# A change to a kernel

A Trainium2 kernel in raw Bass. Each change is traced through the code before it is run; then its result is given, and at the end why.

## The kernel

This version passes the check below. Parts that the changes do not touch are left out, as marked.

~~~python
import concourse.bass as bass
from concourse import mybir
from contextlib import ExitStack
# ... lines 4 to 9 stand in the diff
P = 128
def build(nc, x, ctxT, ctx, w_cq, w_c, w_q, b3, wlT, b_l, wr, br, w1, b1, w2, b2, out):
    N, D = x.shape
    Q = ctx.shape[0]
    E, _, F = w1.shape
    T = N // P
    QT = -(-Q // P)
    QF = Q // P
    QTAIL = Q - QF * P
    QP = QT * P
    FC = F // P
    CH = 512
    NCH = -(-Q // CH)
    GR = 2 * CH
    NG = -(-Q // GR)
    TW = GR // P
    TAILP = QP - (NG - 1) * GR
# ... lines 27 to 32 stand in the diff
    def tiles(e):
        return range(e * TW, min((e + 1) * TW, QT))
    es = ExitStack()
    with es:
        def sb(name, shape, dt=F32):
# ... lines 38 to 51 stand in the diff
        S = sb("S", [P, Q])
        Pf = sb("Pf", [P, 3, GR])
        Phl = sb("Phl", [P, 3, 2, GR], F16)
# ... lines 55 to 60 stand in the diff
        st = sb("st", [P, T, 6])
        rstd = sb("rstd", [P, T])
        sc1 = sb("sc1", [P, T])
        sc2 = sb("sc2", [P, T])
        mxp = sb("mxp", [P, NG])
        mx = sb("mx", [P, T])
        negb = sb("negb", [P, T])
# ... lines 68 to 70 left out
        otmp = sb("otmp", [P, D])
# ... lines 72 to 75 left out
        wl = sb("wl", [P, 4, D])
        blr = sb("blr", [1, D])
        Mrow = sb("Mrow", [P, T])
        m1 = sb("m1", [P, 1])
        m2 = sb("m2", [1, 1])
        nM = sb("nM", [P, 1])
        eb = sb("eb", [P, T])
        es1 = sb("es1", [P, 1])
        Bi = sb("Bi", [P, 1])
        q2c = sb("q2c", [P, 1])
# ... lines 86 to 104 stand in the diff
        psO = es.enter_context(nc.psum_tensor("psO", [P, CH], F32))
# ... lines 106 to 111 stand in the diff
        qtail_landed = sem("qtail_landed")
        late_landed = sem("late_landed")
        w1_landed = sem("w1_landed")
        w2_landed = sem("w2_landed")
        out_landed = sem("out_landed")
        consts_ready = sem("consts_ready")
        tail_zeroed = sem("tail_zeroed")
# ... lines 119 to 123 left out
        qTh_ready = sem("qTh_ready")
        qTl_ready = sem("qTl_ready")
# ... lines 126 to 134 left out
        high_done = sem("high_done")
        low_done = sem("low_done")
        low_pool_done = sem("low_pool_done")
        pv_done = sem("pv_done")
        o_small = sem("o_small")
        o_out = sem("o_out")
        post_pe = sem("post_pe")
# ... lines 142 to 152 stand in the diff
            j0, j1 = n * 8, min(n * 8 + 8, QT)
            return stageN[:, j0 * D:j1 * D].rearrange("p (j d) -> p j d", d=D), j0, j1
        LOW_POOL = (3,)
        LOW_DVE = [e for e in range(NG) if e not in LOW_POOL]
        def wait_low(eng, t, e):
            if e in LOW_POOL:
                eng.wait_ge(low_pool_done, t * len(LOW_POOL) + LOW_POOL.index(e) + 1)
            else:
                eng.wait_ge(low_done, t * len(LOW_DVE) + LOW_DVE.index(e) + 1)
        def piece(e):
            n, w = len(tiles(e)), cols(e, GR)[1] - e * GR
            buf = Phl[:, e % 3, :, :] if e < NG - 1 else Ptail[:, :, :]
            return (buf.rearrange("p a w -> p (a w)"), buf[:, 0, 0:w], buf[:, 1, 0:w],
                    PT[:, 2 * e * TW:2 * e * TW + 2 * n, :])
        @block.sync
        def _(sp):
            sp.dma_start(x_sb[:, :, :], x.rearrange("(t p) d -> p t d", p=P)).then_inc(x_landed, 16)
            for n in range(NG):
                a, b = cols(n, GR)
                sp.dma_start(stageT[:, a:b], ctxT[:, a:b]).then_inc(qT_landed[n], 16)
            for n in range(NG):
                j0, j1 = n * 8, min(n * 8 + 8, QF)
                sp.dma_start(stageN[:, j0 * D:j1 * D].rearrange("p (j d) -> p j d", d=D),
                             ctx[j0 * P:j1 * P, :].rearrange("(j p) d -> p j d", p=P)).then_inc(qn_landed[n], 16)
# ... lines 177 to 188 stand in the diff
                    sp.wait_ge(pv_done, (t - 1) * NG + e + 1)
                else:
                    sp.wait_ge(qn_ready, e + 1)
                src, _, _, dst = piece(e)
                sp.dma_start_transpose(dst, src).then_inc(pT_landed[e], 16)
# ... lines 194 to 204 stand in the diff
            nc.gpsimd.memset(ones[:, :], 1.0).then_inc(consts_ready, 1)
            pool.wait_ge(consts_ready, 2)
            nc.gpsimd.affine_select(out=idf[:, :], in_=idf[:, :], compare_op=ALU.not_equal, fill=1.0, base=0,
# ... lines 208 to 215 stand in the diff
                nc.gpsimd.tensor_tensor(qTl[:, a:b], stageT[:, a:b], qTh[:, a:b],
                                        ALU.subtract).then_inc(qTl_pool_ready, 1)
            for n in range(NG):
                pool.wait_ge(qnh_ready, n + 1)
# ... lines 220 to 231 stand in the diff
                act.dma_start(vecs[:, i:i + 1], v.rearrange("(p o) -> p o", o=1)).then_inc(small_landed, 16)
            act.dma_start(b3s[:, :], b3.rearrange("(p o) -> p o", o=1)).then_inc(small_landed, 16)
# ... lines 234 to 241 stand in the diff
                a, b = cols(n, GR)
                act.wait_ge(qT_landed[n], 16)
                nc.scalar.copy(qTh[:, a:b], stageT[:, a:b]).then_inc(qTh_ready, 1)
            for n in range(NG):
                act.wait_ge(qn_landed[n], 16)
                if n == NG - 1:
                    act.wait_ge(qtail_landed, 16)
                src, j0, j1 = ctx_rows(n)
                nc.scalar.copy(qn[:, j0:j1, 0, :], src).then_inc(qnh_ready, 1)
            def exp_piece(t, e):
# ... lines 252 to 256 left out
                elif not isinstance(t, int):
                    wait_low(act, t - 1, (NG - 1, 4, 5)[e])
                nc.scalar.activation(Pf[:, e % 3, 0:b - a], S[:, a:b], ACT.Exp, bias=negb[:, bass.ds(t, 1)],
                                     accum_out=Lp[:, bass.ds(t * NG + e, 1)]).then_inc(exp_done, 1)
            def high(t, e, has_prev):
                act.wait_ge(exp_done, t * NG + e + 1)
                if e == NG - 1 and has_prev:
# ... lines 264 to 269 stand in the diff
                    act.wait_ge(pT_landed[e + 3], 16 * t)
                _, hi, _, _ = piece(e)
                nc.scalar.copy(hi, Pf[:, e % 3, 0:hi.shape[1]]).then_inc(high_done, 1)
            def step(t, has_prev):
                for e in range(NG):
                    exp_piece(t, e)
                    high(t, e, has_prev)
            step(0, False)
            with act.Fori(1, T) as t:
                step(t, True)
            act.wait_ge(post_dve, 3)
            nc.scalar.activation(eb[:, :], Mrow[:, :], ACT.Exp, bias=nM[:, :],
# ... lines 282 to 296 stand in the diff
            def link(ins):
                chain[0] += 1
                ins.then_inc(dve_chain, 1)
                dve.wait_ge(dve_chain, chain[0])
            def layernorm(src, dst, done, sqrt_sem, sqrt_at, ready_sem):
                for t in range(T):
                    last = nc.vector.bn_stats(out=st[:, t, :], in_=src[:, t, :])
                link(last)
                for t in range(T):
                    last = nc.vector.bn_aggr(out=mv[:, t, :], in_=st[:, t, :])
                link(last)
                nc.vector.tensor_scalar(sc2[:, :], mv[:, :, 1], EPS, None, ALU.add).then_inc(ready_sem, 1)
                dve.wait_ge(sqrt_sem, sqrt_at)
                link(nc.vector.reciprocal(rstd[:, :], sc1[:, :]))
                link(nc.vector.tensor_tensor(sc1[:, :], rstd[:, :], rstd[:, :], ALU.mult))
                link(nc.vector.tensor_tensor(sc1[:, :], sc1[:, :], sc2[:, :], ALU.mult))
                link(nc.vector.tensor_scalar(sc1[:, :], sc1[:, :], -0.5, 1.5, ALU.mult, ALU.add))
                link(nc.vector.tensor_tensor(rstd[:, :], rstd[:, :], sc1[:, :], ALU.mult))
                for t in range(T):
                    nc.vector.tensor_scalar(dst[:, t, :], src[:, t, :], mv[:, t, 0:1], rstd[:, t:t + 1],
                                            ALU.subtract, ALU.mult).then_inc(done, 1)
            dve.wait_ge(x_landed, 16)
            layernorm(x_sb, c_sb, c_ready, sqrt_ready, 1, var_ready)
            dve.wait_ge(small_landed, 16 * NSMALL)
            link(nc.vector.tensor_scalar(vecs16[:, :], vecs[:, 0:2], GS, None, ALU.mult))
            nc.vector.tensor_copy(b3r[:, :], b3s[:, :].broadcast_to([3, T])).then_inc(g_ready, 1)
            for h in range(2):
                a, b = h * CH, (h + 1) * CH
                dve.wait_ge(cT_in_psum, h + 1)
                nc.vector.tensor_copy(cT[:, a:b], psT[h][:, :])
                link(nc.vector.tensor_scalar(g32[:, a:b], psT[h][:, :], vecs16[:, 0:1], vecs16[:, 1:2],
                                             ALU.mult, ALU.add))
                link(nc.vector.tensor_copy(gh[:, a:b], g32[:, a:b]))
                nc.vector.tensor_tensor(gl[:, a:b], g32[:, a:b], gh[:, a:b], ALU.subtract).then_inc(g_ready, 1)
            def low_qT(n):
                a, b = cols(n, GR)
                dve.wait_ge(qTh_ready, n + 1)
                nc.vector.tensor_tensor(qTl[:, a:b], stageT[:, a:b], qTh[:, a:b],
                                        ALU.subtract).then_inc(qTl_ready, 1)
            def scores(u, n, has_prev):
                a, b = cols(n, GR)
                dve.wait_ge(scores_in_psum, u * NG + n + 1)
                if has_prev:
# ... lines 340 to 342 left out
                nc.vector.tensor_scalar(out=S[:, a:b], in0=psS[n % 3][:, 0:b - a], scalar1=1.0 / GS, scalar2=None,
                                        op0=ALU.mult, op1=ALU.max,
                                        accum_out=mxp[:, n:n + 1]).then_inc(scores_out, 1)
            def row_max(u):
                dve.wait_ge(scores_out, (u + 1) * NG)
                nc.vector.tensor_reduce(out=mx[:, bass.ds(u, 1)], in_=mxp[:, :], axis=AX.X,
                                        op=ALU.max).then_inc(max_parts, 1)
                dve.wait_ge(max_parts, u + 1)
                nc.vector.tensor_scalar(negb[:, bass.ds(u, 1)], mx[:, bass.ds(u, 1)], -1.0, LIFT,
                                        ALU.mult, ALU.add).then_inc(negb_ready, 1)
            def low(t, e):
# ... lines 354 to 357 left out
                nc.vector.tensor_tensor(lo, Pf[:, e % 3, 0:hi.shape[1]], hi, ALU.subtract).then_inc(low_done, 1)
            def attended(t, odd):
                nc.vector.tensor_reduce(out=Ls[:, :], in_=Lp[:, bass.ds(t * NG, NG)], axis=AX.X,
                                        op=ALU.add).then_inc(o_small, 1)
# ... lines 362 to 365 left out
                nc.vector.tensor_scalar(otmp[:, :], psA[odd][:, 0:D], Li[:, :], None, ALU.mult).then_inc(o_small, 1)
                dve.wait_ge(o_small, 3 * t + 3)
                nc.vector.scalar_tensor_tensor(out=a_sb[:, bass.ts(t, D)], in0=psA[odd][:, D:2 * D], scalar=Li[:, :],
                                               in1=otmp[:, :], op0=ALU.mult, op1=ALU.add).then_inc(o_out, 1)
            def step(t, odd, has_prev, has_next):
                for e in range(NG):
                    if e == LAG and has_prev:
# ... lines 373 to 385 left out
            step(0, 0, False, True)
            with dve.Fori(1, T - 2, 2) as t:
                step(t, 1, True, True)
                step(t + 1, 0, True, True)
            step(T - 1, 1, True, False)
            attended(T - 1, 1)
            dve.wait_ge(post_pe, 1)
            link(nc.vector.tensor_tensor(Mrow[:, :], mx[:, :], psS[0][:, 0:T], ALU.add))
            nc.vector.tensor_reduce(out=m1[:, :], in_=Mrow[:, :], axis=AX.X, op=ALU.max).then_inc(post_dve, 1)
            dve.wait_ge(post_pe, 2)
            nc.vector.tensor_reduce(out=m2[:, :], in_=psS[1][0:1, 0:P], axis=AX.X, op=ALU.max).then_inc(post_dve, 1)
            dve.wait_ge(post_pe, 3)
            nc.vector.tensor_scalar(nM[:, :], psS[0][:, CH:CH + 1], -1.0, None, ALU.mult).then_inc(post_dve, 1)
            dve.wait_ge(post_pe, 4)
            link(nc.vector.reciprocal(Bi[:, :], psS[1][:, CH:CH + 1]))
            link(nc.vector.tensor_tensor(q2c[:, :], psO[:, 0:1], Bi[:, :], ALU.mult))
            dve.wait_ge(late_landed, 16 * NLATE)
            nc.vector.scalar_tensor_tensor(out=wc2[:, :], in0=wl[:, 3, :], scalar=q2c[:, :], in1=wl[:, 0, :],
                                           op0=ALU.mult, op1=ALU.add).then_inc(post_dve, 1)
            for h in range(2):
                a, b = h * CH, (h + 1) * CH
# ... lines 407 to 417 stand in the diff
                nc.vector.tensor_copy(x2T[:, h * CH:(h + 1) * CH], psT[h][:, :]).then_inc(post_dve, 1)
            dve.wait_ge(post_pe, 11)
            link(nc.vector.tensor_copy(rsc[:, :, :], psO[:, 0:T * E].rearrange("p (t e) -> p t e", e=E)))
# ... lines 421 to 446 stand in the diff
            for t in range(T):
                pe.wait_ge(c_ready, t + 1)
                last = nc.tensor.transpose(psT[t // 4][:, (t % 4) * P:(t % 4 + 1) * P], c_sb[:, t, :], idf[:, :])
                if t % 4 == 3:
                    last.then_inc(cT_in_psum, 1)
            def scores(u, c, has_prev):
                a, b = cols(c, CH)
                n = c // 2
                if c % 2 == 0:
                    if n >= 3:
                        pe.wait_ge(scores_out, u * NG + n - 2)
                    elif has_prev and n == 0:
                        pe.wait_ge(scores_out, u * NG)
                dst = psS[n % 3][:, (c % 2) * CH:(c % 2) * CH + b - a]
                g_h, g_l = gh[:, bass.ts(u, P)], gl[:, bass.ts(u, P)]
                nc.tensor.matmul(dst, g_h, qTh[:, a:b], start=True, stop=False)
                nc.tensor.matmul(dst, g_h, qTl[:, a:b], start=False, stop=False)
                last = nc.tensor.matmul(dst, g_l, qTh[:, a:b], start=False, stop=True)
                if c % 2 == 1 or c == NCH - 1:
                    last.then_inc(scores_in_psum, 1)
            def weighted(t, odd, e, has_prev):
                pe.wait_ge(pT_landed[e], 16 * (t + 1))
                if not has_prev:
                    pe.wait_ge(qn_ready, e + 1)
                if has_prev and e == 0 and (not isinstance(t, int) or t > 1):
                    pe.wait_ge(o_out, t - 1)
                n = len(tiles(e))
                for i, j in enumerate(tiles(e)):
                    nc.tensor.matmul(psA[odd][:, 0:2 * D], PT[:, 2 * e * TW + i, :],
                                     qn[:, j, :, :].rearrange("p a d -> p (a d)"),
                                     start=(j == 0), stop=False, skip_group_check=True)
                    last = nc.tensor.matmul(psA[odd][:, 0:D], PT[:, 2 * e * TW + n + i, :], qn[:, j, 0, :],
                                            start=False, stop=(j == QT - 1), skip_group_check=True)
                last.then_inc(pv_done, 1)
            def step(t, odd, has_prev, has_next):
                for e in range(NG):
# ... lines 483 to 485 left out
                    if e >= LAG:
                        weighted(t, odd, e - LAG, has_prev)
                    elif has_prev:
                        weighted(t - 1, 1 - odd, NG - LAG + e, True)
            pe.wait_ge(g_ready, 3)
            for c in range(NCH):
                if c % 2 == 0 and c // 2 in DVE_LOW:
                    pe.wait_ge(qTl_ready, DVE_LOW.index(c // 2) + 1)
                elif c % 2 == 0:
                    pe.wait_ge(qTl_pool_ready, POOL_LOW.index(c // 2) + 1)
                scores(0, c, False)
            step(0, 0, False, True)
            pe.wait_ge(qn_ready, NG)
            with pe.Fori(1, T - 2, 2) as t:
                step(t, 1, True, True)
                step(t + 1, 0, True, True)
            step(T - 1, 1, True, False)
# ... lines 503 to 505 left out
            nc.tensor.matmul(psS[0][:, 0:T], ones[0:3, :], b3r[:, :], start=True, stop=False, skip_group_check=True)
            for t in range(T):
                last = nc.tensor.matmul(psS[0][:, t:t + 1], cT[:, t * P:(t + 1) * P], vecs[:, 2:3],
                                        start=False, stop=(t == T - 1), skip_group_check=True)
            last.then_inc(post_pe, 1)
            pe.wait_ge(post_dve, 1)
            nc.tensor.transpose(psS[1][0:1, 0:P], m1[:, :], idf[:, :]).then_inc(post_pe, 1)
            pe.wait_ge(post_dve, 2)
            nc.tensor.matmul(psS[0][:, CH:CH + 1], ones[0:1, :], m2[:, :], start=True, stop=True).then_inc(post_pe, 1)
            pe.wait_ge(post_act, 1)
            pe.wait_ge(o_out, T)
            for t in range(T):
                nc.tensor.matmul(psO[:, 0:1], c_sb[:, t, :], eb[:, t:t + 1], start=(t == 0), stop=(t == T - 1))
            nc.tensor.matmul(psS[1][:, CH:CH + 1], ones[:, :], es1[:, :], start=True, stop=True).then_inc(post_pe, 1)
            for t in range(T):
                last = nc.tensor.transpose(psT[t // 4][:, (t % 4) * P:(t % 4 + 1) * P], a_sb[:, t * D:(t + 1) * D],
                                           idf[:, :])
                if t % 4 == 3:
                    last.then_inc(post_pe, 1)
            for h in range(2):
                pe.wait_ge(post_dve, 4 + h + 1)
                for j in range(4):
                    t = 4 * h + j
                    dst = psS[h][:, j * D:(j + 1) * D]
                    r = slice(t * P, (t + 1) * P)
                    nc.tensor.matmul(dst, ones[0:1, :], blr[:, :], start=True, stop=False)
                    nc.tensor.matmul(dst, cT[:, r], wc2[:, :], start=False, stop=False)
                    nc.tensor.matmul(dst, aT[:, r], wl[:, 1, :], start=False, stop=False)
                    last = nc.tensor.matmul(dst, caT[:, r], wl[:, 2, :], start=False, stop=True)
                last.then_inc(post_pe, 1)
            base = 7
            for t in range(T):
                pe.wait_ge(post_dve, base + t + 1)
                last = nc.tensor.transpose(psT[t // 4][:, (t % 4) * P:(t % 4 + 1) * P], x2n[:, t, :], idf[:, :])
                if t % 4 == 3:
                    last.then_inc(post_pe, 1)
            pe.wait_ge(post_dve, base + T + 2)
            for t in range(T):
                dst = psO[:, t * E:(t + 1) * E]
# ... lines 545 to 576 stand in the diff
    from concourse import mybir as _mybir
    from concourse.bass_utils import run_bass_kernel_spmd as _run
    a = {k: _np.asarray(v) for k, v in inputs.items()}
    arrays = {
        "in_x": a["x"][0],
        "in_ctxT": a["ctx_1024"][0].T,
        "in_ctx": a["ctx_1024"][0],
        "in_w_cq": a["L0_xattn_w_cq"],
        "in_w_c": a["L0_xattn_w_c"],
        "in_w_q": a["L0_xattn_w_q"],
        "in_b3": _np.stack([a["L0_xattn_b_cq"], a["L0_xattn_b_c"], a["L0_xattn_b_q"]]),
        "in_wlT": a["L0_xattn_W_l"].T,
        "in_b_l": a["L0_xattn_b_l"],
# ... lines 590 to 596 stand in the diff
    arrays = {k: _np.ascontiguousarray(v) for k, v in arrays.items()}
    nc = _bacc.Bacc("TRN2", target_bir_lowering=False, num_devices=1)
    args = [nc.dram_tensor(k, v.shape, _mybir.dt.from_np(v.dtype), kind="ExternalInput").ap()
            for k, v in arrays.items()]
    args.append(nc.dram_tensor("out_x", arrays["in_x"].shape, _mybir.dt.float32, kind="ExternalOutput").ap())
    build(nc, *args)
    r = _run(nc, [arrays], core_ids=[0])
    return r.results[0]["out_x"][None]
~~~

## The check

Each version is built for the chip and then run in the instruction-level simulator with its race detector on. The run must end, and the outputs must be finite and agree with the reference within bounds. A version can fail by a data race, a semaphore race, a deadlock, NaN or inf, wrong values, a read of memory that it has not written, or a refusal by the build. The simulator fills memory that was never written with NaN and refuses most reads of bytes that still belong to an earlier tile.

## Change 1, to the kernel above

~~~diff
--- before.py
+++ after.py
@@ -4,6 +4,7 @@
 import math
 F32 = mybir.dt.float32
 F16 = mybir.dt.float16
+I32 = mybir.dt.int32
 ACT = mybir.ActivationFunctionType
 ALU = mybir.AluOpType
 AX = mybir.AxisListType
@@ -27,6 +28,12 @@
     GS = 16.0
     LIFT = 14 * math.log(2.0)
     EPS = 1e-5
+    NB = T + E - 1
+    ROUTE_CONSTS = 17
+    ROW = 2 * D + 1
+    NOWHERE = 1 << 20
+    RING = 3
+    XRE = E * F + (F + D) + (F + D) // 2
     LAG = 4
     def cols(k, size):
         return k * size, min((k + 1) * size, Q)
@@ -38,14 +45,13 @@
             return es.enter_context(nc.sbuf_tensor(name, shape, dt))
         def sem(name):
             return es.enter_context(nc.semaphore(name))
-        x_sb = sb("x_sb", [P, T, D])
         c_sb = sb("c_sb", [P, T, D])
         cT = sb("cT", [P, N])
-        g32 = sb("g32", [P, N])
         gh = sb("gh", [P, N], F16)
         gl = sb("gl", [P, N], F16)
         stageT = sb("stageT", [P, Q])
-        w2f = sb("w2f", [P, E * FC * D])
+        w1p = sb("w1p", [P, 2, E * F], F16)
+        w2p = sb("w2p", [P, 2, E * F], F16)
         qTh = sb("qTh", [P, Q], F16)
         qTl = sb("qTl", [P, Q], F16)
         qn = sb("qn", [P, QT, 2, D], F16)
@@ -55,6 +61,7 @@
         Ptail = sb("Ptail", [P, 2, TAILP], F16)
         PT = sb("PT", [P, 2 * QT, P], F16)
         a_sb = sb("a_sb", [P, N])
+        g32 = a_sb
         idf = sb("idf", [P, P])
         ones = sb("ones", [P, P])
         mv = sb("mv", [P, T, 2])
@@ -86,19 +93,50 @@
         wc2 = sb("wc2", [P, D])
         wrs = sb("wrs", [P, E])
         brs = sb("brs", [1, E])
-        rsc = sb("rsc", [P, T, E])
-        rmx = sb("rmx", [P, T])
+        stageN = PT[:, :, :].rearrange("p j c -> p (j c)").bitcast(F32)
+        x_re = stageT[:, XRE:XRE + N].rearrange("p (t d) -> p t d", d=D)
+        b12 = stageT[:, XRE + N:XRE + N + (F + D) // 2].bitcast(F16)
+        pick = stageT[:, E * F:E * F + E * P // 2].bitcast(F16).rearrange("p (e w) -> p e w", w=P)
+        before = sb("before", [P, P], F16)
+        ones16 = sb("ones16", [P, P], F16)
         iota_e = sb("iota_e", [P, E])
-        cand = sb("cand", [P, T, E])
-        oneh = sb("oneh", [P, T, E])
-        b1s = sb("b1s", [P, E, FC])
-        b2s = sb("b2s", [1, E, D])
+        ints = sb("ints", [P, NB * E], I32)
+        kedge = sb("kedge", [P, E, T])
+        slot_no = sb("slot_no", [P, NB, E])
+        tri = sb("tri", [P, E, E])
+        token = sb("token", [P, T], I32)
+        ids = sb("ids", [P, RING], I32)
+        aT, caT = S[:, 0:N], S[:, N:2 * N]
+        at = [0]
+        def carve(n, dt=F32):
+            at[0] += n
+            return S[:, at[0] - n:at[0]].bitcast(dt) if dt != F32 else S[:, at[0] - n:at[0]]
+        xblk = carve(RING * D).rearrange("p (r d) -> p r d", d=D)
+        rest = carve(NB * (D + 1)).rearrange("p (b w) -> p b w", w=D + 1)
+        hf = carve(RING * F).rearrange("p (r f) -> p r f", f=F)
+        more = carve(E * T).rearrange("p (a b) -> p a b", b=T)
+        rank = carve(T * E).rearrange("p (a b) -> p a b", b=E)
+        rsc = carve(T * E).rearrange("p (a b) -> p a b", b=E)
+        cand = carve(T * E).rearrange("p (a b) -> p a b", b=E)
+        past = carve(NB * E).rearrange("p (a b) -> p a b", b=E)
+        oneh = carve(T * E // 2, F16).rearrange("p (a b) -> p a b", b=E)
+        nblk, sblk, eblk = carve(E), carve(E), carve(E)
+        posf, rmx, bexpf = carve(T), carve(T), carve(NB)
+        pos, bexp = carve(T, I32), carve(NB, I32)
+        empty = Phl[:, 2, :, :].rearrange("p a w -> p (a w)").bitcast(F32)[:, 0:ROW]
+        Pc = Phl[:, :, :, :].rearrange("p r a w -> p (r a w)")
+        hp = Pc[:, 0:RING * 2 * F].rearrange("p (r a f) -> p r a f", r=RING, a=2)
+        xTp = Pc[:, RING * 2 * F:RING * 2 * F + RING * 2 * P].rearrange("p (r a w) -> p r a w", r=RING, a=2)
+        pay = Pf[:, :, :].rearrange("p r w -> p (r w)")[:, 0:T * ROW].rearrange("p (t w) -> p t w", w=ROW)
+        x2n = pay[:, :, 0:D]
+        x1 = pay[:, :, D:2 * D]
         stageN = PT[:, :, :].rearrange("p j c -> p (j c)").bitcast(F32)
-        aT, caT = S[:, 0:N], S[:, N:2 * N]
-        hT = S[:, 2 * N:2 * N + 2 * FC * CH].rearrange("p (a f n) -> p a f n", a=2, f=FC)
-        x1 = Pf[:, 0, :].rearrange("p (t d) -> p t d", d=D)
-        x2n = Pf[:, 1, :].rearrange("p (t d) -> p t d", d=D)
-        x2T = Pf[:, 2, :]
+        x2T = stageN[:, 0:N]
+        yf = stageT[:, 0:RING * D].rearrange("p (r d) -> p r d", d=D)
+        yt = stageT[:, RING * D:2 * RING * D].rearrange("p (r d) -> p r d", d=D)
+        x_sb = Pf[:, 0, :].rearrange("p (t d) -> p t d", d=D)
+        b12f = stageT[0:40, E * F:E * F + F + D]
+        b12t = stageT[0:40, E * F + F + D:E * F + F + D + (F + D) // 2].bitcast(F16)
         psS = [es.enter_context(nc.psum_tensor(f"psS{i}", [P, GR], F32)) for i in range(3)]
         psX = es.enter_context(nc.psum_tensor("psX", [P, CH], F32))
         psT = [psS[2][:, 0:CH], psS[2][:, CH:GR], psX]
@@ -106,6 +144,7 @@
         psA = [psO, psX]
         bankS = [psS[0][:, 0:CH], psS[0][:, CH:GR], psS[1][:, 0:CH], psS[1][:, CH:GR]]
         x_landed = sem("x_landed")
+        x_re_landed = sem("x_re_landed")
         small_landed = sem("small_landed")
         qT_landed = [sem(f"qT_landed{n}") for n in range(NG)]
         qn_landed = [sem(f"qn_landed{n}") for n in range(NG)]
@@ -142,11 +181,36 @@
         post_dve = sem("post_dve")
         post_act = sem("post_act")
         dve_chain = sem("dve_chain")
+        route_consts = sem("route_consts")
+        w_high = sem("w_high")
+        w_low = sem("w_low")
+        b12_landed = sem("b12_landed")
+        b12_ready = sem("b12_ready")
+        empty_ready = sem("empty_ready")
+        slots_emptied = sem("slots_emptied")
+        tokens_ready = sem("tokens_ready")
+        route_ready = sem("route_ready")
+        experts_ready = sem("experts_ready")
+        pos_ready = sem("pos_ready")
+        rows_sent = sem("rows_sent")
+        x_blk_landed = [sem(f"x_blk_landed{i}") for i in range(RING)]
+        rest_landed = sem("rest_landed")
+        xT_in_psum = sem("xT_in_psum")
+        xT_high = sem("xT_high")
+        xT_low = sem("xT_low")
         h_in_psum = sem("h_in_psum")
         gelu_done = sem("gelu_done")
+        h_high = sem("h_high")
+        h_low = sem("h_low")
         y_in_psum = sem("y_in_psum")
-        y_added = sem("y_added")
+        y_part = sem("y_part")
+        y_ready = sem("y_ready")
+        y_landed = [sem(f"y_landed{i}") for i in range(RING)]
+        xs = nc.dram_tensor("rows_by_expert", [NB * P, ROW], F32).ap()
         block = es.enter_context(nc.Block())
+        psH = [psS[i][:, 0:CH] for i in range(RING)]
+        psY = [psS[i][:, CH:CH + 2 * D] for i in range(RING)]
+        psXT = [psX, psO, psX]
         POOL_LOW = (3, 5)
         DVE_LOW = [n for n in range(NG) if n not in POOL_LOW]
         def ctx_rows(n):
@@ -177,12 +241,17 @@
             sp.wait_ge(tail_zeroed, 1)
             sp.dma_start(stageN[0:QTAIL, QF * D:QT * D], ctx[QF * P:Q, :]).then_inc(qtail_landed, 16)
             sp.dma_start(wl[:, :, :], wlT.rearrange("(k p) o -> p k o", p=P)).then_inc(late_landed, 16)
+            sp.wait_ge(empty_ready, 2)
+            sp.dma_start(xs.rearrange("(k p) w -> p k w", p=P),
+                         empty[:, :].unsqueeze(1).broadcast_to([P, NB, ROW])).then_inc(slots_emptied, 16)
             sp.wait_ge(qTl_ready, len(DVE_LOW))
             sp.wait_ge(qTl_pool_ready, len(POOL_LOW))
             sp.dma_start(stageT[:, 0:E * F].rearrange("p (e f) -> p e f", f=F),
                          w1.rearrange("e h f -> h e f")).then_inc(w1_landed, 16)
-            sp.dma_start(w2f[:, :].rearrange("p (e k d) -> p e k d", k=FC, d=D),
-                         w2.rearrange("e (k p) d -> p e k d", p=P)).then_inc(w2_landed, 16)
+            sp.dma_start(x_re, x.rearrange("(t p) d -> p t d", p=P)).then_inc(x_re_landed, 16)
+            for r in (0, 32):
+                sp.dma_start(b12f[r:r + E, 0:F], b1).then_inc(b12_landed, 16)
+                sp.dma_start(b12f[r:r + E, F:F + D], b2).then_inc(b12_landed, 16)
             def transpose(t, e, has_prev):
                 wait_low(sp, t, e)
                 if has_prev:
@@ -194,11 +263,22 @@
             for t in range(T):
                 for e in range(NG):
                     transpose(t, e, t > 0)
-            sp.wait_ge(y_added, 2 * E * 4 + 1)
-            sp.dma_start(out.rearrange("(t p) d -> p t d", p=P), x1[:, :, :]).then_inc(out_landed, 16)
-            sp.wait_ge(out_landed, 16)
+                if t == T // 2 - 1:
+                    sp.wait_ge(w_low, T // 2)
+                    sp.dma_start(stageT[:, 0:E * F].rearrange("p (e k d) -> p e k d", k=FC, d=D),
+                                 w2.rearrange("e (k p) d -> p e k d", p=P)).then_inc(w2_landed, 16)
+            sp.wait_ge(rows_sent, 16 * T)
+            for i in range(RING):
+                sp.dma_start(xblk[:, i, :], xs[i * P:(i + 1) * P, 0:D]).then_inc(x_blk_landed[i], 16)
+            sp.dma_start(rest[:, :, :],
+                         xs.rearrange("(b p) w -> p b w", p=P)[:, :, D:ROW]).then_inc(rest_landed, 16)
+            with sp.Fori(0, NB // RING - 1) as k:
+                for i in range(RING):
+                    sp.wait_ge(xT_in_psum, k * RING + i + 1)
+                    sp.dma_start(xblk[:, i, :],
+                                 xs[bass.ds((k * RING + RING + i) * P, P), 0:D]).then_inc(x_blk_landed[i], 16)
         NSMALL = 6
-        NLATE = 4
+        NLATE = 2
         @block.gpsimd
         def _(pool):
             nc.gpsimd.memset(idf[:, :], 0.0).then_inc(consts_ready, 1)
@@ -208,8 +288,10 @@
                                     pattern=[[-1, P]], channel_multiplier=1).then_inc(consts_ready, 1)
             nc.gpsimd.memset(stageN[:, QF * D:QT * D], 0.0).then_inc(tail_zeroed, 1)
             nc.gpsimd.memset(Ptail[:, :, :], 0.0).then_inc(consts_ready, 1)
-            for e in range(E):
-                nc.gpsimd.memset(iota_e[:, e:e + 1], float(e)).then_inc(consts_ready, 1)
+            nc.gpsimd.memset(empty[:, :], 0.0).then_inc(empty_ready, 1)
+            pool.wait_ge(empty_ready, 1)
+            nc.gpsimd.iota(empty[:, 2 * D:ROW].bitcast(I32), pattern=[[0, 1]], base=NOWHERE,
+                           channel_multiplier=0).then_inc(empty_ready, 1)
             for n in POOL_LOW:
                 a, b = cols(n, GR)
                 pool.wait_ge(qTh_ready, n + 1)
@@ -220,12 +302,69 @@
                 src, j0, j1 = ctx_rows(n)
                 nc.gpsimd.tensor_tensor(qn[:, j0:j1, 1, :], src, qn[:, j0:j1, 0, :],
                                         ALU.subtract).then_inc(qn_ready, 1)
-            with pool.Fori(0, T) as t:
+            step = [0]
+            def then(ins):
+                step[0] += 1
+                ins.then_inc(route_consts, 1)
+                pool.wait_ge(route_consts, step[0])
+            def numbers(dst, n, pattern, base=0):
+                then(nc.gpsimd.iota(ints[:, 0:n], pattern=pattern, base=base, channel_multiplier=0))
+                then(nc.gpsimd.tensor_copy(dst, ints[:, 0:n]))
+            numbers(iota_e[:, :], E, [[1, E]])
+            numbers(kedge[:, :, :].rearrange("p e k -> p (e k)"), E * T, [[0, E], [P, T]])
+            numbers(slot_no[:, :, :].rearrange("p b e -> p (b e)"), NB * E, [[1, NB], [0, E]])
+            then(nc.gpsimd.memset(tri[:, :, :], 1.0))
+            then(nc.gpsimd.affine_select(out=tri[:, :, :], in_=tri[:, :, :], compare_op=ALU.is_gt, fill=0.0, base=0,
+                                         pattern=[[1, E], [-1, E]], channel_multiplier=0))
+            then(nc.gpsimd.memset(ones16[:, :], 1.0))
+            then(nc.gpsimd.affine_select(out=before[:, :], in_=ones16[:, :], compare_op=ALU.is_gt, fill=0.0, base=0,
+                                         pattern=[[1, P]], channel_multiplier=-1))
+            then(nc.gpsimd.iota(token[:, :], pattern=[[P, T]], base=0, channel_multiplier=1))
+            pool.wait_ge(b12_landed, 64)
+            then(nc.gpsimd.memset(b12[:, :], 0.0))
+            then(nc.gpsimd.tensor_copy(b12[0:E, :], b12f[0:E, :]))
+            then(nc.gpsimd.tensor_copy(b12t[32:32 + E, :], b12f[32:32 + E, :]))
+            nc.gpsimd.tensor_tensor(b12[32:32 + E, :], b12f[32:32 + E, :], b12t[32:32 + E, :],
+                                    ALU.subtract).then_inc(b12_ready, 1)
+            pool.wait_ge(b12_ready, 1)
+            then(nc.gpsimd.memset(pick[:, :, :], 0.0))
+            for r in (0, 32):
+                then(nc.gpsimd.affine_select(out=pick[:, :, :], in_=pick[:, :, :], compare_op=ALU.not_equal, fill=1.0,
+                                             base=-r, pattern=[[-1, E], [0, P]], channel_multiplier=1))
+            WC = E * F // (T // 2)
+            def beside(t, first, parts, landed):
+                at = pool.snap((t - first) * WC, min_val=0, max_val=E * F - WC)
                 for e in LOW_POOL:
                     pool.wait_ge(high_done, t * NG + e + 1)
                     _, hi, lo, _ = piece(e)
                     nc.gpsimd.tensor_tensor(lo, Pf[:, e % 3, 0:hi.shape[1]], hi,
                                             ALU.subtract).then_inc(low_pool_done, 1)
+                src = stageT[:, bass.ds(at, WC)]
+                pool.wait_ge(landed, 16)
+                nc.gpsimd.tensor_copy(parts[:, 0, bass.ds(at, WC)], src).then_inc(w_high, 1)
+                pool.wait_ge(w_high, t + 1)
+                nc.gpsimd.tensor_tensor(parts[:, 1, bass.ds(at, WC)], src,
+                                        parts[:, 0, bass.ds(at, WC)], ALU.subtract).then_inc(w_low, 1)
+            with pool.Fori(0, T // 2) as t:
+                beside(t, 0, w1p, w1_landed)
+            with pool.Fori(T // 2, T) as t:
+                beside(t, T // 2, w2p, w2_landed)
+            pool.wait_ge(post_dve, 15)
+            nc.gpsimd.tensor_copy(pay[:, :, 2 * D:ROW].bitcast(I32), token[:, :].unsqueeze(2)).then_inc(tokens_ready, 1)
+            pool.wait_ge(tokens_ready, 1)
+            pool.wait_ge(slots_emptied, 16)
+            pool.wait_ge(pos_ready, 1)
+            for t in range(T):
+                pool.indirect_dma_start(out=xs, out_offset=bass.IndirectOffsetOnAxis(ap=pos[:, t:t + 1], axis=0),
+                                        in_=pay[:, t, :], in_offset=None).then_inc(rows_sent, 16)
+            for b in range(NB):
+                i = b % RING
+                pool.wait_ge(y_ready, b + 1)
+                pool.indirect_dma_start(out=out, out_offset=bass.IndirectOffsetOnAxis(ap=ids[:, i:i + 1], axis=0),
+                                        in_=yf[:, i, :], in_offset=None, bounds_check=N - 1,
+                                        oob_is_err=False).then_inc(y_landed[i], 16)
+            for i in range(RING):
+                pool.wait_ge(y_landed[i], 16 * (NB // RING))
         @block.scalar
         def _(act):
             for i, v in enumerate((w_cq, w_q, w_c)):
@@ -234,8 +373,6 @@
             act.dma_start(blr[:, :], b_l.rearrange("(o d) -> o d", o=1)).then_inc(small_landed, 16)
             act.dma_start(brs[:, :], br.rearrange("(o d) -> o d", o=1)).then_inc(small_landed, 16)
             act.dma_start(wrs[:, :], wr).then_inc(late_landed, 16)
-            act.dma_start(b2s[:, :, :], b2.rearrange("(o e) d -> o e d", o=1)).then_inc(late_landed, 16)
-            act.dma_start(b1s[:, :, :], b1.rearrange("p (e k) -> p e k", k=FC)).then_inc(late_landed, 16)
             act.wait_ge(var_ready, 1)
             nc.scalar.activation(sc1[:, :], sc2[:, :], ACT.Sqrt).then_inc(sqrt_ready, 1)
             for n in range(NG):
@@ -264,6 +401,8 @@
                     act.wait_ge(pT_landed[e], 16 * t)
                 elif e == NG - 1:
                     act.wait_ge(consts_ready, 4)
+                elif e == 2 and not has_prev:
+                    act.wait_ge(slots_emptied, 16)
                 elif e >= 3:
                     act.wait_ge(pT_landed[e - 3], 16 * (t + 1))
                 elif has_prev:
@@ -282,15 +421,28 @@
                                  accum_out=es1[:, :]).then_inc(post_act, 1)
             act.wait_ge(post_dve, 7)
             nc.scalar.activation(sc1[:, :], sc2[:, :], ACT.Sqrt).then_inc(post_act, 1)
-            act.wait_ge(late_landed, 16 * NLATE)
-            for i in range(2 * E):
-                e, h = i // 2, i % 2
-                for f in range(FC):
-                    act.wait_ge(h_in_psum, i * FC + f + 1)
-                    if i >= 2 and f == 0:
-                        act.wait_ge(y_in_psum, (i - 1) * 4)
-                    nc.scalar.activation(hT[:, i % 2, f, :], bankS[f], ACT.Gelu,
-                                         bias=b1s[:, e, f:f + 1]).then_inc(gelu_done, 1)
+            def x_high(b, i):
+                act.wait_ge(xT_in_psum, b + 1)
+                if not isinstance(b, int) or b >= RING:
+                    act.wait_ge(h_in_psum, b - RING + 1)
+                nc.scalar.copy(xTp[:, i, 0, :], psXT[i][:, 0:P]).then_inc(xT_high, 1)
+            def hidden(b, i):
+                act.wait_ge(h_in_psum, b + 1)
+                if not isinstance(b, int) or b >= RING:
+                    act.wait_ge(h_low, b - RING + 1)
+                    act.wait_ge(y_in_psum, b - RING + 1)
+                nc.scalar.activation(hf[:, i, :], psH[i], ACT.Gelu).then_inc(gelu_done, 1)
+                act.wait_ge(gelu_done, b + 1)
+                nc.scalar.copy(hp[:, i, 0, :], hf[:, i, :]).then_inc(h_high, 1)
+            for i in range(RING):
+                x_high(i, i)
+            hidden(0, 0)
+            hidden(1, 1)
+            with act.Fori(0, NB // RING - 1) as k:
+                for i in range(RING):
+                    x_high(k * RING + RING + i, i)
+                    hidden(k * RING + 2 + i, (2 + i) % RING)
+            hidden(NB - 1, (NB - 1) % RING)
         @block.vector
         def _(dve):
             chain = [0]
@@ -407,11 +559,12 @@
                 dve.wait_ge(post_pe, 5 + h)
                 link(nc.vector.tensor_copy(aT[:, a:b], psT[h][:, :]))
                 nc.vector.tensor_tensor(caT[:, a:b], aT[:, a:b], cT[:, a:b], ALU.mult).then_inc(post_dve, 1)
+            dve.wait_ge(x_re_landed, 16)
             for h in range(2):
                 dve.wait_ge(post_pe, 7 + h)
                 link(nc.vector.tensor_tensor(x1[:, 4 * h:4 * h + 4, :],
                                              psS[h][:, 0:CH].rearrange("p (t d) -> p t d", d=D),
-                                             x_sb[:, 4 * h:4 * h + 4, :], ALU.add))
+                                             x_re[:, 4 * h:4 * h + 4, :], ALU.add))
             layernorm(x1, x2n, post_dve, post_act, 2, post_dve)
             for h in range(2):
                 dve.wait_ge(post_pe, 9 + h)
@@ -421,26 +574,64 @@
             link(nc.vector.tensor_reduce(out=rmx[:, :], in_=rsc[:, :, :], axis=AX.X, op=ALU.max))
             link(nc.vector.tensor_tensor(cand[:, :, :], rsc[:, :, :],
                                          rmx[:, :].unsqueeze(2).broadcast_to([P, T, E]), ALU.is_lt))
-            dve.wait_ge(consts_ready, 4 + E)
+            dve.wait_ge(route_consts, ROUTE_CONSTS)
             iob = iota_e[:, :].unsqueeze(1).broadcast_to([P, T, E])
             link(nc.vector.tensor_scalar(cand[:, :, :], cand[:, :, :], float(E), None, ALU.mult))
             link(nc.vector.tensor_tensor(cand[:, :, :], cand[:, :, :], iob, ALU.add))
             link(nc.vector.tensor_reduce(out=rmx[:, :], in_=cand[:, :, :], axis=AX.X, op=ALU.min))
-            link(nc.vector.tensor_tensor(oneh[:, :, :], iob,
-                                         rmx[:, :].unsqueeze(2).broadcast_to([P, T, E]), ALU.is_equal))
-            nadd = 0
-            for i in range(2 * E):
-                e, h = i // 2, i % 2
-                dve.wait_ge(y_in_psum, 4 * i + 4)
-                for j in range(4):
-                    t = 4 * h + j
-                    if i >= 2:
-                        dve.wait_ge(y_added, 4 * (i - 2) + j + 1)
-                    nc.vector.scalar_tensor_tensor(out=x1[:, t, :], in0=psT[i % 2][:, j * D:(j + 1) * D],
-                                                   scalar=oneh[:, t, e:e + 1], in1=x1[:, t, :],
-                                                   op0=ALU.mult, op1=ALU.add).then_inc(y_added, 1)
-            dve.wait_ge(y_added, 8 * E)
-            nc.vector.tensor_copy(sc1[:, 0:1], sc2[:, 0:1]).then_inc(y_added, 1)
+            nc.vector.tensor_tensor(oneh[:, :, :], iob, rmx[:, :].unsqueeze(2).broadcast_to([P, T, E]),
+                                    ALU.is_equal).then_inc(post_dve, 1)
+            dve.wait_ge(post_pe, 12)
+            link(nc.vector.tensor_tensor(more[:, :, :], psS[1][:, 0:E].unsqueeze(2).broadcast_to([P, E, T]),
+                                         kedge[:, :, :], ALU.is_gt))
+            link(nc.vector.tensor_reduce(out=nblk[:, :], in_=more[:, :, :], axis=AX.X, op=ALU.add))
+            link(nc.vector.tensor_tensor(more[:, :, :], tri[:, :, :],
+                                         nblk[:, :].unsqueeze(1).broadcast_to([P, E, E]), ALU.mult))
+            link(nc.vector.tensor_reduce(out=sblk[:, :], in_=more[:, :, :], axis=AX.X, op=ALU.add))
+            link(nc.vector.tensor_tensor(eblk[:, :], sblk[:, :], nblk[:, :], ALU.add))
+            link(nc.vector.tensor_scalar(sblk[:, :], sblk[:, :], float(P), None, ALU.mult))
+            link(nc.vector.tensor_tensor(rank[:, :, :], psS[0][:, 0:T * E].rearrange("p (t e) -> p t e", e=E),
+                                         sblk[:, :].unsqueeze(1).broadcast_to([P, T, E]), ALU.add))
+            link(nc.vector.tensor_tensor(rank[:, :, :], rank[:, :, :], oneh[:, :, :], ALU.mult))
+            link(nc.vector.tensor_reduce(out=posf[:, :], in_=rank[:, :, :], axis=AX.X, op=ALU.add))
+            nc.vector.tensor_copy(pos[:, :], posf[:, :]).then_inc(pos_ready, 1)
+            link(nc.vector.tensor_tensor(past[:, :, :], eblk[:, :].unsqueeze(1).broadcast_to([P, NB, E]),
+                                         slot_no[:, :, :], ALU.is_le))
+            link(nc.vector.tensor_reduce(out=bexpf[:, :], in_=past[:, :, :], axis=AX.X, op=ALU.add))
+            nc.vector.tensor_scalar(bexp[:, :], bexpf[:, :], float(E - 1), None, ALU.min).then_inc(experts_ready, 1)
+            def x_low(b, i):
+                dve.wait_ge(xT_high, b + 1)
+                nc.vector.tensor_tensor(xTp[:, i, 1, :], psXT[i][:, 0:P], xTp[:, i, 0, :],
+                                        ALU.subtract).then_inc(xT_low, 1)
+            def hidden_low(b, i):
+                dve.wait_ge(h_high, b + 1)
+                nc.vector.tensor_tensor(hp[:, i, 1, :], hf[:, i, :], hp[:, i, 0, :], ALU.subtract).then_inc(h_low, 1)
+            def finish(b, i):
+                dve.wait_ge(y_in_psum, b + 1)
+                nc.vector.tensor_tensor(yt[:, i, :], psY[i][:, 0:D], rest[:, bass.ds(b, 1), 0:D], ALU.add)\
+                    .then_inc(y_part, 1)
+                dve.wait_ge(y_part, b + 1)
+                nc.vector.tensor_copy(ids[:, i:i + 1], rest[:, bass.ds(b, 1), D:D + 1].bitcast(I32))
+                nc.vector.tensor_tensor(yf[:, i, :], psY[i][:, D:2 * D], yt[:, i, :], ALU.add).then_inc(y_ready, 1)
+            for i in range(RING):
+                x_low(i, i)
+            hidden_low(0, 0)
+            hidden_low(1, 1)
+            dve.wait_ge(rest_landed, 16)
+            for i in range(RING):
+                x_low(RING + i, i)
+                hidden_low(2 + i, (2 + i) % RING)
+                finish(i, i)
+            with dve.Fori(1, NB // RING - 1) as k:
+                for i in range(RING):
+                    x_low(k * RING + RING + i, i)
+                    hidden_low(k * RING + 2 + i, (2 + i) % RING)
+                    dve.wait_ge(y_landed[i], 16 * k)
+                    finish(k * RING + i, i)
+            hidden_low(NB - 1, (NB - 1) % RING)
+            for b in range(NB - RING, NB):
+                dve.wait_ge(y_landed[b % RING], 16 * (b // RING))
+                finish(b, b % RING)
         @block.tensor
         def _(pe):
             pe.wait_ge(consts_ready, 3)
@@ -545,32 +736,75 @@
                 nc.tensor.matmul(dst, ones[0:1, :], brs[:, :], start=True, stop=False)
                 last = nc.tensor.matmul(dst, x2T[:, t * P:(t + 1) * P], wrs[:, :], start=False, stop=True)
             last.then_inc(post_pe, 1)
-            def down(i):
-                e, h = i // 2, i % 2
-                pe.wait_ge(gelu_done, (i + 1) * FC)
-                if i >= 2:
-                    pe.wait_ge(y_added, 4 * (i - 1))
-                for j in range(4):
-                    dst = psT[i % 2][:, j * D:(j + 1) * D]
-                    nc.tensor.matmul(dst, ones[0:1, :], b2s[:, e, :], start=True, stop=False)
-                    for f in range(FC):
-                        last = nc.tensor.matmul(dst, hT[:, i % 2, f, j * P:(j + 1) * P],
-                                                w2f[:, (e * FC + f) * D:(e * FC + f + 1) * D],
-                                                start=False, stop=(f == FC - 1))
-                    last.then_inc(y_in_psum, 1)
-            pe.wait_ge(w1_landed, 16)
-            for i in range(2 * E):
-                e, h = i // 2, i % 2
+            pe.wait_ge(post_dve, 18)
+            nc.tensor.matmul(psS[0][:, 0:T * E], before[:, :], oneh[:, :, :].rearrange("p t e -> p (t e)"),
+                             start=True, stop=False, skip_group_check=True)
+            for t in range(T - 1):
+                nc.tensor.matmul(psS[0][:, (t + 1) * E:T * E], ones16[:, :],
+                                 oneh[:, t, :].unsqueeze(1).broadcast_to([P, T - 1 - t, E]),
+                                 start=False, stop=(t == T - 2), skip_group_check=True)
+            for t in range(T):
+                last = nc.tensor.matmul(psS[1][:, 0:E], ones16[:, :], oneh[:, t, :], start=(t == 0), stop=(t == T - 1))
+            last.then_inc(post_pe, 1)
+            def turn(lap, i):
+                pe.wait_ge(x_blk_landed[i], 16 * (lap + 1))
+                b = lap * RING + i
+                ago = (1, 3, 2)[i]
+                if not isinstance(b, int) or b >= ago:
+                    pe.wait_ge(xT_low, b - ago + 1)
+                nc.tensor.transpose(psXT[i][:, 0:P], xblk[:, i, :], idf[:, :]).then_inc(xT_in_psum, 1)
+            def expert(b):
+                return pe.value_load(bexp[0:1, bass.ds(b, 1)], min_val=0, max_val=E - 1)
+            def up(b, i, fresh):
+                e = expert(b)
+                pe.wait_ge(xT_low, b + 1)
+                if not fresh:
+                    pe.wait_ge(gelu_done, b - RING + 1)
+                pe.wait_ge(b12_ready, 1)
                 for f in range(FC):
-                    if i >= 1:
-                        pe.wait_ge(gelu_done, (i - 1) * FC + f + 1)
-                    nc.tensor.matmul(bankS[f], stageT[:, e * F + f * P:e * F + (f + 1) * P],
-                                     x2T[:, h * CH:(h + 1) * CH], start=True, stop=True).then_inc(h_in_psum, 1)
-                if i == 1:
-                    pe.wait_ge(w2_landed, 16)
-                if i >= 1:
-                    down(i - 1)
-            down(2 * E - 1)
+                    dst = psH[i][:, f * P:(f + 1) * P]
+                    w_h, w_l = (w1p[:, a, bass.ds(e * F + f * P, P)] for a in range(2))
+                    nc.tensor.matmul(dst, w_h, xTp[:, i, 0, :], start=True, stop=False)
+                    nc.tensor.matmul(dst, w_h, xTp[:, i, 1, :], start=False, stop=False)
+                    nc.tensor.matmul(dst, w_l, xTp[:, i, 0, :], start=False, stop=False)
+                    last = nc.tensor.matmul(dst, b12[:, f * P:(f + 1) * P],
+                                            pick[:, bass.ds(e, 1), :].rearrange("p o w -> p (o w)"),
+                                            start=False, stop=True)
+                last.then_inc(h_in_psum, 1)
+            def down(b, i, fresh):
+                e = expert(b)
+                pe.wait_ge(h_low, b + 1)
+                if not fresh:
+                    pe.wait_ge(y_ready, b - RING + 1)
+                for f in range(FC):
+                    nc.tensor.matmul(psY[i].rearrange("p (a d) -> p a d", a=2), hp[:, i, 0, f * P:(f + 1) * P],
+                                     w2p[:, :, bass.ds(e * F + f * P, P)],
+                                     start=(f == 0), stop=False, skip_group_check=True)
+                    nc.tensor.matmul(psY[i][:, 0:D], hp[:, i, 1, f * P:(f + 1) * P],
+                                     w2p[:, 0, bass.ds(e * F + f * P, P)],
+                                     start=False, stop=False, skip_group_check=True)
+                nc.tensor.matmul(psY[i][:, 0:D], pick[:, bass.ds(e, 1), :].rearrange("p o w -> p (o w)"),
+                                 b12[:, F:F + D], start=False, stop=True, skip_group_check=True).then_inc(y_in_psum, 1)
+            pe.wait_ge(b12_ready, 1)
+            pe.wait_ge(route_consts, ROUTE_CONSTS)
+            pe.wait_ge(w_low, T)
+            for i in range(RING):
+                turn(0, i)
+            pe.wait_ge(experts_ready, 1)
+            up(0, 0, True)
+            up(1, 1, True)
+            for i in range(RING):
+                turn(1, i)
+                up(2 + i, (2 + i) % RING, i == 0)
+                down(i, i, True)
+            with pe.Fori(1, NB // RING - 1) as k:
+                for i in range(RING):
+                    turn(k + 1, i)
+                    up(k * RING + 2 + i, (2 + i) % RING, False)
+                    down(k * RING + i, i, False)
+            up(NB - 1, (NB - 1) % RING, False)
+            for b in range(NB - RING, NB):
+                down(b, b % RING, False)
 def kernel(**inputs):
     import numpy as _np
     import concourse.bacc as _bacc
@@ -590,7 +824,7 @@
         "in_wr": a["L0_ffn_wr"],
         "in_br": a["L0_ffn_br"],
         "in_w1": a["L0_ffn_w1"],
-        "in_b1": a["L0_ffn_b1"].reshape(8, 4, 128).transpose(2, 0, 1).reshape(128, 32),
+        "in_b1": a["L0_ffn_b1"],
         "in_w2": a["L0_ffn_w2"],
         "in_b2": a["L0_ffn_b2"],
     }
~~~

### Trace

1. Hunks in order.
- Constants: NB = T+E-1 = 15 (T = 8 and E = 8, from `reshape(8, 4, 128)`), ROW = 257, RING = 3, XRE = 4096+640+320 = 5056.
- Buffers: `x_sb`, `g32`, `w2f`, `b1s` and `b2s` go. `w1p`, `w2p`, small constants and integer tiles come. Aliases are laid over S, stageT, Phl, Pf and PT.
- About thirty semaphores, DRAM `rows_by_expert`, and PSUM views `psH`, `psY`, `psXT`.
- SP: empty-slot fill, x reload, biases, w2 load at t = 3, block loads. The final store goes.
- Pool: constants, weight splitting, scatter in and out. NLATE becomes 2.
- ACT, DVE and PE: routed expert pipeline. Host: raw `b1`.

2. Alias extents.
- `carve` sums 384+1935+1536+64+192+120+32+24+31+23 = 4341 columns of S.
- `(NG - 1, 4, 5)[e]` with three buffers gives NG = 7, so Q exceeds 6144.
- stageT: weights 0..4096, b12f 4096..4736, b12t 4736..5056, x_re 5056..6080, b12 6080..6400. The slice fits only if Q is at least 6400, and the setup giving Q is not printed.
- Pf: 8*257 = 2056 of 3072. Phl: 3072+768 = 3840 of 6144.
- Space: +32768+2028 against -24576-5024 is about +5.2 KB. Q and some tiles are unseen, so the total cannot be formed.

3. Is `x_sb` in Pf[:, 0] overwritten too soon? The first overwrite is exp piece 0, which needs scores. PE starts scores behind `g_ready`, which DVE raises after `layernorm(x_sb, ...)`. Later, x1 adds `x_re` behind `x_re_landed`. `g32 = a_sb` is last read by DVE for `gl`, long before `attended` writes it.

4. `empty` lies in Phl[:, 2]. Pool memsets, waits for 1, writes the iota, and SP waits for 2. ACT's first write there is `high(0, 2)`, and `elif e == 2 and not has_prev` waits for `slots_emptied`. Piece 6 needs `consts_ready` 4: idf, ones, select and Ptail make exactly four without the iota memsets.

5. Can SP and Pool block each other here? Pool fills `empty` before its qTl work, while SP waits for `empty_ready` before `qTl_pool_ready`. The orders agree. SP then sends w1, x_re and four bias DMAs. Pool waits for `b12_landed` 64 only after its qn work, which ACT feeds without needing `slots_emptied`. No cycle.

6. `route_consts`: three `numbers` give 6; tri 8; ones16 and before 10; token 11; b12 memset and two copies 14; pick memset and two selects 17. This equals ROUTE_CONSTS. Each waits for its own completion, which answers the Trainium skill's GPSIMD warning that consecutive Pool instructions are no barrier between cores. `pick` covers b12f only after `pool.wait_ge(b12_ready, 1)`. Every b12 and pick partition is memset, so unused contraction rows are zero.

7. Weights: WC = 1024. Trips t = 0..3 split w1 at offsets 0, 1024, 2048 and 3072. SP issues w2 after t = 3's transposes and `w_low` 4, which Pool reaches at the end of trip 3. Trips 4..7 wait for `w2_landed`. PE waits for `w_low` 8. Pool takes the low piece first in each trip, so SP's transposes of that trip are not held behind that trip's weights.

8. post_dve: m1, m2, nM, wc2 = 4; caT 6; variance 7; x2n 15; x2T 17; oneh 18. Pool's 15 covers x2n and the earlier linked x1. PE's 18 covers oneh. post_pe reaches 11 at routing and 12 at the counts. `late_landed` has two DMAs, wl and wrs.

9. Routing arithmetic. `before[p, j]` is 1 for j > p, so the first matmul ranks within a tile, and ones16 adds earlier tiles. `more` counts 128k below the total, giving ceil(count/128). The tri product makes an exclusive prefix sum. At most 8+7 = 15 blocks result. `past` counts experts ended by slot b, clamped to 7. Positions are unique and below 1920. PSUM appears as one input per VectorE instruction.

10. Does any PSUM bank still have a reader when reused? psS[0] and psS[1] counts are read in linked instructions before `experts_ready`, which PE awaits before `up(0)`. psXT shares psX between i = 0 and i = 2. `ago = (1, 3, 2)` makes b = 2 wait for xT_low 1, b = 3 for 3, b = 4 for 2, b = 5 for 4: always the bank's previous user. x_low itself follows x_high. psH and psY are different banks of psS[i]; rewriting needs `gelu_done` b-2 and `y_ready` b-2.

11. Pipeline, first trips. PE: turns 0-2, up 0, up 1, turn 3, up 2, down 0, turn 4, up 3, down 1.
- ACT: x_high 0-2, hidden 0, hidden 1, x_high 3, hidden 2.
- DVE: x_low 0-2, hidden_low 0 and 1, x_low 3, hidden_low 2, finish 0.
- x_high 3 needs h_in_psum 1. hidden 2 needs up 2, which needs xT_low 3. finish 0 needs down 0, which needs h_low 1. SP reloads block 3 after transpose 0. Everything advances.

12. Middle, k = 1, i = 0: turn 6 needs xT_low 6; up 5 needs gelu_done 3; down 3 needs y_ready 1; finish 3 waits for y_landed[0] 16, from block 0. Last: loops end with turn 14, up 13, down 11, hidden 13; tails do up 14, down 12-14, finish 12-14 at y_landed 64. SP trips 0..3 load blocks 3..14. Pool ends at 80, five DMAs per semaphore. Counts agree.

13. Ring rewrites. xTp high waits for h_in_psum b-2; hp high for y_in_psum b-2; hf for h_low b-2. yf and ids wait for y_landed[i], so no two flights share one of these semaphores. The ids copy has no increment; the Trainium skill's TensorE page calls the VectorE queue strict FIFO, and the later yf write carries `y_ready`.

14. First reads of moved data. xblk and rest overlay aT and caT; `rows_sent` 128 stands behind post_dve 15, after PE's reads. All eight scatters are required, so sharing that counter is harmless. Empty slots hold zeros and 1<<20, skipped by `bounds_check=N - 1`. yf overlays w2's staging, ordered through `w_low`.

15. Could concurrent scatters race? They name distinct rows of xs and of out, and `slots_emptied` precedes them. Whether the detector takes an indirect write as its whole tensor is not shown.

16. Operands: fp16 pairs meet in every new matmul, biases included. psY's first write covers 256 columns of its own bank, and later adds stay inside. `rest[:, bass.ds(b, 1), 0:D]` is [P, 1, D] beside [P, D]: equal element counts, though the builder's shape rule is not printed.

17. Weighing: no printed line yields a fault. Remaining doubts are space, the shape rule and indirect-write tracking. The riskiest new access is the reuse of yf and ids under an in-flight scatter, closed by `dve.wait_ge(y_landed[i], 16 * k)`. The forecast is a pass.

Verdict before the run: it passes the check (chance of passing: 76 in 100).

### Result

The version passed the check.

## Why change 1 passed

A near version failed with a data race:

~~~text
RaceCondition: Single-core race (core 0)
WRITE(stageT) without proper synchronization with prior op READ(stageT) which is DVE instruction #50, but this WRITE is only synchronized with DVE instructions through #17.
Prior Instruction I-870 : DVE TensorTensor wait:S[qTh_ready]>=7 out=[dt.float16@qTl_set+6144:[[6404, 128], [1, 260]]] in=[dt.float32@stageT_set+6144:[[6404, 128], [1, 260]], dt.float16@qTh_set+6144:[[6404, 128], [1, 260]]] op=AluOpType.subtract  update:S[qTl_ready]++1
Current Instruction I-351 :  PL Memset wait:S[route_consts]>=11 out=[dt.float16@stageT_set+12160:[[12808, 128], [1, 640]]] mode=Const constant=0  update:S[route_consts]++1
~~~

From that version to this one (the hunks that bear on the fault; 4 others are left out):

~~~diff
--- before.py
+++ after.py
@@ -321,6 +321,6 @@
                                          pattern=[[1, P]], channel_multiplier=-1))
             then(nc.gpsimd.iota(token[:, :], pattern=[[P, T]], base=0, channel_multiplier=1))
+            pool.wait_ge(b12_landed, 64)
             then(nc.gpsimd.memset(b12[:, :], 0.0))
-            pool.wait_ge(b12_landed, 64)
             then(nc.gpsimd.tensor_copy(b12[0:E, :], b12f[0:E, :]))
             then(nc.gpsimd.tensor_copy(b12t[32:32 + E, :], b12f[32:32 + E, :]))
~~~

The place that the near version broke is `then(nc.gpsimd.memset(b12[:, :], 0.0))`. `b12` lies in `stageT` from column XRE + N = 6080 to 6400. `low_qT` on DVE reads the transposed context there from column 6144 on (columns below that belong to piece 5, which Pool subtracts itself), and Pool itself never waits on `qTl_ready`.

The line that orders them is `pool.wait_ge(b12_landed, 64)`, placed before the memset. SP issues the four bias DMAs only after `sp.wait_ge(qTl_ready, len(DVE_LOW))`, which is 5. So 64 implies that all five DVE subtractions have completed, the last piece included.

In the near version the same wait stood after the memset. Its message names both ends. The memset I-351 writes from fp16 element 12160, which is fp32 column 6080. DVE's I-870 reads columns 6144 to 6404 and increments `qTl_ready`. Pool was ordered with DVE only through #17, and the read is #50. Columns 6144 to 6400 were therefore written with nothing ordering the write after the read.

The rule comes from the code and the message: a write over an aliased buffer needs a wait that reaches its last reader on another engine. The hunk at `oneh` also supplies the increment that `pe.wait_ge(post_dve, 18)` counts. Its absence alone was not run.

The trace in hindsight. The forecast was right, but its stated reasons did not close the place that broke in the near version. Steps 5 and 6 come nearest. Step 5 asks of `b12_landed` 64 only whether SP and Pool block each other, and step 6 counts the memset and looks at contraction rows. Neither asks who still reads `stageT` at columns 6080 to 6400, although step 2 had those extents.

The `reshape(8, 4, 128)` that step 1 cites gives E = 8 and not T. Step 2 left Q open, and the message's pitch gives 6404, so the slice fits. The pass settles, for this build and simulator, that the space suffices, that the shapes of step 16 are accepted and that the scatters of step 15 are not reported as a race; how the detector bounds an indirect write stays unshown. It settles nothing about the chip.

To carry over. When a change lays new scratch over an input staging buffer, list every engine that still reads those columns, and check that the first write, a clearing memset included, stands after a wait that implies the last such read.
